# A change to a kernel

A Trainium2 kernel in Tile. Each change is traced through the code before it is run; then its result is given, and at the end why.

## The inputs

From the reference program:

~~~python
kernel_name = 'mk_prb_d2_jaxref_r8_4bf721'
~~~

The reference program's inputs, by name, type and shape:

~~~text
L0_attn_x: float32 [2, 1024, 512]
L0_attn_Wqkv: float32 [512, 384]
L0_attn_bqkv: float32 [384]
L0_attn_Wo: float32 [128, 512]
L0_attn_bo: float32 [512]
L0_ffn_W_res: float32 [16, 512]
L0_ffn_W_pre: float32 [4, 512]
L0_ffn_W_post: float32 [4, 512]
L0_ffn_H_res_base: float32 [4, 4]
L0_ffn_H_pre_base: float32 [4]
L0_ffn_H_post_base: float32 [4]
L0_ffn_gate: float32 [1]
L0_ffn_W_branch: float32 [128, 128]
L1_attn_Wq: float32 [4096, 512]
L1_attn_Wk_down: float32 [256, 512]
L1_attn_Wv_down: float32 [256, 512]
L1_attn_Wk_up: float32 [1024, 256]
L1_attn_Wv_up: float32 [1024, 256]
L1_attn_Wo: float32 [512, 4096]
L1_ffn_weight: float32 [512, 512]
L1_ffn_lora_A: float32 [8, 512, 16]
L1_ffn_lora_B: float32 [8, 16, 512]
L1_ffn_gw1: float32 [32, 512]
L1_ffn_gb1: float32 [32]
L1_ffn_ln_gamma: float32 [32]
L1_ffn_ln_beta: float32 [32]
L1_ffn_gw2: float32 [8, 32]
L1_ffn_gb2: float32 [8]
~~~

## The kernel

This version passes the check below. Parts that the changes do not touch are left out, as marked.

~~~python
import itertools
import math
from contextlib import ExitStack
import concourse.bass as bass
import concourse.tile as tile
from concourse import mybir
from concourse._compat import with_exitstack
F16 = mybir.dt.float16
F32 = mybir.dt.float32
AF = mybir.ActivationFunctionType
ALU = mybir.AluOpType
AX = mybir.AxisListType
PSUM = bass.MemoryType.PSUM
P = 128
S = 1024
NB = 2
NT = S // P
H = 512
NC = H // P
NH = 32
NG = 8
NEG = -1e+30
CAPACITY = 768.0
LN_EPS = 1e-5
RMS_EPS = 1.1920929e-07
FB, HB, PB, LB, XB = 4, 4, 3, 3, 4
LG = ((0, 1, 2, 3), (4, 5, 6, 7))
MP = (1, 3, 6, 7)
NP = (1, 3, 5, 7)
LP = ((0, 1, 2, 4, 5, 6, 7), (0,))
F0 = (((0, 1, 2, 3), (4, 5, 6, 7)), (range(0, 8),))
FP = ((0, 2, 0, 2, 0, 2, 0, 2), (1, 1, 1, 1, 1, 1, 1, 1))
X1 = 4
SH = 4
SK0, SKN, MX0 = 1, 120, 18
QA, QB, QNA, QNB, AA, AB = 0, 4, 4, 4, 6, 14
WA, WB, KV, KVN, LQ, LW = 12, 16, 4, 13, 5, 5
BS, BP, BV = 4, 3, 1
CQ, CV = (0, 1), (1, 0)
PSCALE = 16384.0
@with_exitstack
def tile_model(ctx: ExitStack, tc: tile.TileContext, out: bass.AP, a: dict):
    nc = tc.nc
    V, A, G = nc.vector, nc.scalar, nc.gpsimd
    const = ctx.enter_context(tc.tile_pool(name="const", bufs=1))
    sb = ctx.enter_context(tc.tile_pool(name="sb", bufs=2))
    ps = ctx.enter_context(tc.tile_pool(name="ps", bufs=2, space=PSUM))
    count = [0]
    def T(tag, shape, dt=F32, bufs=None):
        count[0] += 1
        kw = {} if bufs is None else {"bufs": bufs}
        return sb.tile(shape, dt, tag=tag, name=f"{tag}_{count[0]}", **kw)
    def C(name, shape, dt=F32):
        return const.tile(shape, dt, tag=name, name=name)
    def PP(shape=(P, 512)):
        count[0] += 1
        return ps.tile(list(shape), F32, tag="pp", name=f"pp_{count[0]}", bufs=BP)
    def bc(ap, axis, n):
        return ap.unsqueeze(axis).to_broadcast(
            [*ap.shape[:axis], n, *ap.shape[axis:]])
    PASSES = ((0, 0), (0, 1), (1, 0))
    def mm3(dst, pairs):
        n = len(pairs)
        for i, (lhs, rhs) in enumerate(pairs):
            for j, (l, r) in enumerate(PASSES):
                nc.tensor.matmul(dst, lhs(l), rhs(r),
                                 start=(i == 0 and j == 0),
                                 stop=(i == n - 1 and j == 2))
    def split_pool(stage, hl_hi, hl_lo, scale):
        G.tensor_scalar(stage, stage, scale, 1.0, ALU.mult, ALU.mult)
        G.tensor_scalar(hl_hi, stage, 1.0, 1.0, ALU.mult, ALU.mult)
        G.tensor_tensor(hl_lo, stage, hl_hi, ALU.subtract)
    def split_dve(src, hl_hi, hl_lo, scale):
        V.tensor_scalar(hl_hi, src, scale, None, ALU.mult)
        V.scalar_tensor_tensor(hl_lo, src, scale, hl_hi, ALU.mult, ALU.subtract)
    def evac(src, hl_hi, hl_lo, scale):
        A.activation(hl_hi, src, AF.Copy, scale=scale)
        return V.scalar_tensor_tensor(hl_lo, src, scale, hl_hi, ALU.mult, ALU.subtract)
    A.preload_act_table_set("natural_log_exp_and_others")
    mask = C("mask", [P, 512])
    G.memset(mask, 0.0)
    G.affine_select(mask[:, 384:512], mask[:, 384:512], [[-1, P]],
                    ALU.is_ge, NEG, base=0, channel_multiplier=1)
    ones = C("ones", [P, P], F16)
    G.memset(ones, 1.0)
# ... lines 86 to 89 left out
    def load_x(b):
        for t in range(NT):
            acc[b, t] = C(f"acc{b}_{t}", [P, H])
            nc.sync.dma_start(acc[b, t], a["x"][(b * NT + t) * P:(b * NT + t + 1) * P, :])
    load_x(0)
    w0 = T("cmp", [P, NC * 2 * S], F16, bufs=1)
    cut = [0]
    def part0(*shape):
        n = math.prod(shape)
        v = w0[:, cut[0]:cut[0] + n]
        cut[0] += n
        return v
    wqk0 = part0(NC, 2, 256).rearrange("p (c l n) -> p c l n", c=NC, l=2)
    wv0 = part0(NC, 2, 152).rearrange("p (c l n) -> p c l n", c=NC, l=2)
    wb0 = part0(2, P).rearrange("p (l n) -> p l n", l=2)
    wo0 = T("wo", [P, 2, H], F16, bufs=4)
    st_v = T("P", [P, NC, 152], bufs=PB)
    nc.sync.dma_start(st_v.rearrange("p c n -> p (c n)"), a["Wvr"])
    consts = C("consts", [P, 385])
    nc.sync.dma_start(consts, a["consts"].partition_broadcast(P))
    base24, gate, gb1 = consts[:, 0:24], consts[:, 24:25], consts[:, 25:57]
    gam, bet, gb2 = consts[:, 57:89], consts[:, 89:121], consts[:, 121:129]
    gw2 = consts[:, 129:385]
    st_qk = T("P", [P, NC, 256], bufs=PB)
    nc.sync.dma_start(st_qk.rearrange("p c n -> p (c n)"), a["Wqk"])
    bqkv = C("bqkv", [P, 3])
    nc.sync.dma_start(bqkv, a["bqkv"])
    st_o = T("P", [P, 5 * P], bufs=PB)
    nc.sync.dma_start(st_o, a["Wbo"])
    bo_st = T("Q", [1, H], bufs=2)
    nc.sync.dma_start(bo_st, a["bo"].unsqueeze(0))
    bo = T("wo", [1, 2, H], F16, bufs=4)
    row = C("row", [1, P], F16)
    G.memset(row, 32.0)
    gs = C("gs", [P, 2])
    def split_w0a():
        evac(st_v[:, :, 128:152], wv0[:, :, 0, 128:152], wv0[:, :, 1, 128:152], 256.0)
        evac(st_v[:, :, 0:128], wv0[:, :, 0, 0:128], wv0[:, :, 1, 0:128], 8.0)
    def split_w0b():
        evac(st_qk, wqk0[:, :, 0, :], wqk0[:, :, 1, :], 8.0)
        A.activation(bqkv, bqkv, AF.Copy, scale=32.0)
        split_pool(st_o[:, 0:P], wb0[:, 0], wb0[:, 1], 32.0)
        split_pool(st_o[:, P:], wo0[:, 0], wo0[:, 1], 32.0)
        split_pool(bo_st, bo[:, 0], bo[:, 1], 32.0)
        A.activation(gs[:, 1:2], gate, AF.Exp, scale=-1.0)
        V.tensor_scalar(gs[:, 0:1], gs[:, 1:2], 1.0, 4.0, ALU.add, ALU.mult)
        V.reciprocal(gs[:, 0:1], gs[:, 0:1])
        V.tensor_tensor(gs[:, 1:2], gs[:, 1:2], gs[:, 0:1], ALU.mult)
    last_pool, last_row, last_T = [None], [None], [None]
    last_hi, last_lo, last_hm = [None], [None], [None]
    def after(*insts):
        st = ExitStack()
        for i in insts:
            st.enter_context(tc.issue_after(i.ins))
        return st
    def rsqrt(y, ve, tag):
        t = T(tag, list(ve.shape), bufs=2)
        A.activation(t, ve, AF.Ln)
        A.activation(y, t, AF.Exp, scale=-0.5)
        V.tensor_tensor(t, y, y, ALU.mult)
        V.tensor_tensor(t, t, ve, ALU.mult)
        V.tensor_scalar(t, t, -0.5, 1.5, ALU.mult, ALU.add)
        V.tensor_tensor(y, y, t, ALU.mult)
    def layernorm(b, tag):
        mv = C(f"mv{tag}{b}", [P, NT, 2])
        rs = C(f"rs{tag}{b}", [P, 3, NT])
        return mv, rs
    def layernorm_tiles(b, mv, rs, ts):
        ve = T("ve", [P, NT], bufs=2)
        sl = slice(ts[0], ts[-1] + 1)
        for t in ts:
            st = T("bnst", [P, 6], bufs=2)
            V.bn_stats(st, acc[b, t])
            V.bn_aggr(mv[:, t, :], st)
        V.tensor_scalar(ve[:, sl], mv[:, sl, 1], LN_EPS, None, ALU.add)
        rsqrt(rs[:, 0, sl], ve[:, sl], "rs")
        V.tensor_scalar(rs[:, 2, sl], rs[:, 0, sl], 4.0, None, ALU.mult)
        V.scalar_tensor_tensor(rs[:, 1, sl], mv[:, sl, 0], -1.0, rs[:, 2, sl],
                               ALU.mult, ALU.mult)
    def normed_T(b, mv, rs, t, dst, pool, tags=(("f2k", FB), ("h2k", HB))):
        xn = T(tags[0][0], [P, NC, P], bufs=tags[0][1])
        xf = xn.rearrange("p c d -> p (c d)")
        hl = T(tags[1][0], [P, NC, 2, P], F16, bufs=tags[1][1])
        if pool == 2:
            A.activation(xf, acc[b, t], AF.Identity, scale=rs[:, 2, t:t + 1], bias=rs[:, 1, t:t + 1])
        elif pool:
            G.tensor_scalar(xf, acc[b, t], rs[:, 2, t:t + 1], rs[:, 1, t:t + 1], ALU.mult, ALU.add)
        else:
            V.tensor_scalar(xf, acc[b, t], rs[:, 2, t:t + 1], rs[:, 1, t:t + 1], ALU.mult, ALU.add)
        last_hi[0] = A.activation(hl[:, :, 0, :], xn, AF.Copy)
        eng = G if pool else V
        lo = eng.tensor_tensor(hl[:, :, 1, :], xn, hl[:, :, 0, :], ALU.subtract)
        (last_pool if pool else last_lo)[0] = lo
        last_T[0] = nc.sync.dma_start_transpose(dst, hl.rearrange("p c l d -> p (c l d)"))
    def proj_T(w, xT, half):
        p = PP()
        sl = slice(4 * half, 4 * half + 4)
        mm3(p, [(lambda l, c=c: w(c, l), lambda r, c=c: xT[:, sl, 2 * c + r, :])
                for c in range(NC)])
        return p
    def rows_scores(Q, K, i, causal):
        W = P * (i + 1) if causal else S
        pieces = [(0, W)] if W <= 512 else [(0, W // 2), (W // 2, W // 2)]
        got = []
        for o, w in pieces:
            count[0] += 1
            pt = ps.tile([P, 512], F32, tag="s", name=f"s_{count[0]}", bufs=BS)
            mm3(pt[:, :w], [(lambda l: Q[:, l, i * P:(i + 1) * P],
                             lambda r: K[:, r, o:o + w])])
            got.append((o, w, pt))
        return got
    def rows_exp(pieces, causal, scale):
        W = pieces[-1][0] + pieces[-1][1]
        Pm = T("P", [P, S], bufs=PB)
        nm = T("nm", [P, 2], bufs=4)
        last = None
        for k, (o, w, pt) in enumerate(pieces):
            first = 1.0e30 if last is None else last
            if causal and o + w == W:
                last_row[0] = V.tensor_tensor_reduce(Pm[:, o:o + w], pt[:, :w], mask[:, 512 - w:],
                                       -scale, first, ALU.add, ALU.min,
                                       nm[:, k:k + 1])
            else:
                last_row[0] = V.tensor_scalar(Pm[:, o:o + w], pt[:, :w], -scale, first,
                                ALU.mult, ALU.min, accum_out=nm[:, k:k + 1])
            last = nm[:, k:k + 1]
        r = T("r", [P, 2], bufs=4)
        A.activation(Pm[:, :W], Pm[:, :W], AF.Exp, bias=last, scale=-1.0,
                     accum_out=r[:, 0:1])
        return Pm, r, W
    def rows_hi(Pm, r, W, pool):
        V.reciprocal(r[:, 1:2], r[:, 0:1])
        A.activation(r[:, 1:2], r[:, 1:2], AF.Copy, scale=PSCALE)
        hl = T("Phl", [P, NT, 2, P], F16, bufs=LB)
        p3 = Pm[:, :W].rearrange("p (j k) -> p j k", k=P)
        if pool:
            A.activation(Pm[:, :W], Pm[:, :W], AF.Copy, scale=r[:, 1:2])
            A.activation(hl[:, :W // P, 0, :], p3, AF.Copy)
        else:
            A.activation(hl[:, :W // P, 0, :], p3, AF.Copy, scale=r[:, 1:2])
        return hl
    def rows_lo(Pm, r, W, pool, hl, dst):
        n = W // P
        p3 = Pm[:, :W].rearrange("p (j k) -> p j k", k=P)
        if pool:
            G.tensor_tensor(hl[:, :n, 1, :], p3, hl[:, :n, 0, :], ALU.subtract)
        else:
            V.scalar_tensor_tensor(hl[:, :n, 1, :], p3, r[:, 1:2], hl[:, :n, 0, :],
                                   ALU.mult, ALU.subtract)
        nc.sync.dma_start_transpose(dst[:, 0:2 * n, :],
                                    hl[:, :n].rearrange("p j l k -> p (j l k)"))
    pending = []
    def row_step(Q, K, i, causal, scale, dst, pool):
        if Q is not None:
            pieces = rows_scores(Q, K, i, causal)
        if pending:
            *what, d = pending.pop()
            old = (*what, rows_hi(*what), d)
        else:
            old = None
        if Q is not None:
            pending.append((*rows_exp(pieces, causal, scale), pool, dst()))
        if old:
            rows_lo(*old)
    def attn_out(Vh, PT, half, causal):
        count[0] += 1
        p = ps.tile([P, 4, P], F32, tag="av", name=f"av_{count[0]}", bufs=BV)
        nj = 4 * half + 4 if causal else NT
        for j in range(nj):
            q0 = max(0, j - 4 * half) if causal else 0
            for k, (l, r) in enumerate(PASSES):
                nc.tensor.matmul(p[:, q0:, :], Vh(j, l), PT[:, q0:, 2 * j + r, :],
                                 start=(j == 0 and k == 0),
                                 stop=(j == nj - 1 and k == 2))
        return p
    SC0 = 1.0 / (math.sqrt(128.0) * 1024.0)
    logit, Hm, sk = {}, {}, {}
    def front0(b):
        mv, rs = layernorm(b, "a")
        xT = T("xT", [P, NT, 2 * NC, P], F16, bufs=1)
        for ts in F0[b]:
            layernorm_tiles(b, mv, rs, ts)
            for t in ts:
                if b == 0:
                    tags = ("AO", 8), (("h2k", HB), ("wo", 4))[t % 2]
                    normed_T(b, mv, rs, t, xT[:, t], FP[b][t], tags)
                    if t == X1:
                        with tc.issue_after(last_T[0].ins):
                            load_x(1)
                else:
                    normed_T(b, mv, rs, t, xT[:, t], FP[b][t])
            if b == 0 and ts[0] == 0:
                split_w0a()
        lead = [x[0] for x in (last_pool, last_hi, last_lo)]
# ... lines 284 to 291 left out
        Vh = T("V", [P, NT, 2, P], F16, bufs=2)
# ... lines 293 to 306 left out
        hh = C(f"hh{b}", [P, NT, 2, 4])
# ... lines 308 to 319 left out
        Q = T("Q", [P, 2, S], F16, bufs=2)
        K = T("K", [P, 2, S], F16, bufs=2)
        for half in range(2):
            sl = slice(512 * half, 512 * half + 512)
            for k, dst in ((0, Q), (1, K)):
                p = proj_T(lambda c, l: wqk0[:, c, l, k * P:(k + 1) * P], xT, half)
                if CQ[b]:
                    qf = T("f2k", [P, 512], bufs=FB)
                    A.activation(qf, p, AF.Identity, bias=bqkv[:, k:k + 1])
                    A.activation(dst[:, 0, sl], qf, AF.Copy)
                    G.tensor_tensor(dst[:, 1, sl], qf, dst[:, 0, sl], ALU.subtract)
                    continue
                A.activation(dst[:, 0, sl], p, AF.Identity, bias=bqkv[:, k:k + 1])
                V.scalar_tensor_tensor(dst[:, 1, sl], p, bqkv[:, k:k + 1],
                                       dst[:, 0, sl], ALU.add, ALU.subtract)
        return Q, K, Vh, xT, hh, rs
    def branch0(b, xT, hh):
        y4s = []
        for t in range(NT):
            p = PP((P, 4, P))
            for n in range(4):
                mm3(p[:, n], [(lambda l: xT[:, t, 2 * n + l, :], lambda r: wb0[:, r, :])])
            y4 = T("AO", [P, 4, P], bufs=8)
            for n in range(4):
                A.activation(y4[:, n], p[:, n], AF.Copy, scale=hh[:, t, 0, n:n + 1])
            y4s.append(y4)
        return y4s
    def branch0_add(b, t, y4, hh):
        G.tensor_tensor(y4[:, 0:2], y4[:, 0:2], y4[:, 2:4], ALU.add)
        y = T("y", [P, P], bufs=2)
        G.tensor_tensor(y, y4[:, 0], y4[:, 1], ALU.add)
        G.tensor_tensor(y4, bc(y, 1, 4), bc(hh[:, t, 1, :], 2, P), ALU.mult)
        af = acc[b, t]
        G.tensor_tensor(af, af, y4.rearrange("p i c -> p (i c)"), ALU.add)
    def attn0_rows(b, half, Q, K):
        PT = T("PTb", [P, 4, 2 * NT, P], F16, bufs=1)
        for i in range(4 * half, 4 * half + 4):
            row_step(Q, K, i, False, SC0, lambda: PT[:, i % 4], i in LP[b])
        row_step(None, None, None, None, None, None, None)
        return PT
    def attn0_out(b, half, Vh, PT):
        p = attn_out(lambda j, l: Vh[:, j, l, :], PT, half, False)
        p = p.rearrange("p a b -> p (a b)")
        ao = T("f2k", [P, 512], bufs=FB)
        bv = bqkv[:, 2:3]
        A.activation(ao, p, AF.Identity, bias=bv, scale=1.0 / PSCALE)
        hl = T("wo", [P, 2, 512], F16, bufs=4)
        A.activation(hl[:, 0], ao, AF.Copy)
        G.tensor_tensor(hl[:, 1], ao, hl[:, 0], ALU.subtract)
        for q in range(4):
            t = 4 * half + q
            p = PP()
            for r in range(2):
                nc.tensor.matmul(p, row, bo[:, r], start=(r == 0), stop=False)
            for k, (l, r) in enumerate(PASSES):
                nc.tensor.matmul(p, hl[:, l, q * P:(q + 1) * P], wo0[:, r, :],
                                 start=False, stop=(k == 2))
            V.scalar_tensor_tensor(acc[b, t], p, 1.0 / 1024.0, acc[b, t], ALU.mult, ALU.add)
    def sinkhorn(b, lg, lo=0, hi=NT):
# ... lines 379 to 390 left out
        def over_i(x):
            return bc(x, 2, 4)
        def over_j(x):
            return bc(f1(x), 2, 4)
# ... lines 395 to 421 left out
        E = V if b == 0 else G
# ... lines 423 to 442 left out
        for n in range(4):
            last_hm[0] = V.tensor_scalar(Hb[:, :, n, n], Hb[:, :, n, n], gs[:, 1:2], None, ALU.add)
    def mix0(b, t, rs, pool):
        xr = T("xr", [P, H], bufs=XB)
        with after(t0):
# ... lines 448 to 450 left out
        for j in range(NC):
            xj = xr[:, j * P:(j + 1) * P]
            if pool:
                m = T("f2k", [P, H], bufs=FB)
                for i in range(NC):
                    A.activation(m[:, i * P:(i + 1) * P], xj, AF.Copy, scale=Hm[b][:, t, i, j:j + 1])
                G.tensor_tensor(acc[b, t], acc[b, t], m, ALU.add)
                continue
            for i in range(NC):
                d = acc[b, t][:, i * P:(i + 1) * P]
                V.scalar_tensor_tensor(d, xj, Hm[b][:, t, i, j:j + 1], d, ALU.mult, ALU.add)
    SC1 = 1.0 / (math.sqrt(128.0) * 128.0)
    xT1, cmp, last_lat = {}, {}, [None]
    def lat_weights():
        wl = T("PTa", [P, 4, 2, NC, P], F16, bufs=1)
        for mc in range(4):
            st = T("f2k", [P, NC, P], bufs=FB)
            nc.gpsimd.dma_start(st, a["Wlat"][mc])
            split_pool(st, wl[:, mc, 0], wl[:, mc, 1], 32.0)
        return wl
    def lat_block(b, wl, th):
        return proj_T(lambda c, l: wl[:, l, c, :], xT1[b], th)
    def lat_evac(b, mc, th, p):
        cm = cmp[b]
        for hh in range(2):
            h = 2 * mc + hh
            for par in range(2):
                src = p[hh * 64:hh * 64 + 64, :].rearrange("p (m a e) -> p e a m", a=4, e=2)[:, par]
                dst = cm[par * 64:par * 64 + 64, :, :, h * P + 64 * th:h * P + 64 * th + 64]
                last_lat[0] = evac(src, dst[:, :, 0, :], dst[:, :, 1, :], 0.125)
    def latents(b, wl=None):
        cmp[b] = T("cmp", [P, NC, 2, S], F16, bufs=1)
        if wl is not None:
            for th in range(2):
                for mc in range(4):
                    lat_evac(b, mc, th, lat_block(b, wl[:, mc], th))
            return
        for mc in range(4):
            st = T("f2k", [P, NC, P], bufs=FB)
            nc.gpsimd.dma_start(st, a["Wlat"][mc])
            w1 = T("wq", [P, 2, NC, P], F16, bufs=2)
            split_pool(st, w1[:, 0], w1[:, 1], 32.0)
            for th in range(2):
                lat_evac(b, mc, th, lat_block(b, w1, th))
    def load_w(tag, src, scale, bufs):
        st = T("f2k", [P, 512], bufs=FB)
        nc.gpsimd.dma_start(st, src)
        hl = T(tag, [P, 2, 512], F16, bufs=bufs)
        split_pool(st, hl[:, 0], hl[:, 1], scale)
        return hl
    def kv(b, g):
        w = load_w("h2k", a["Wup"][g], 32.0, HB).rearrange("p l (s c d) -> p l s c d", s=2, c=2)
        cm = cmp[b]
        K = T("K", [P, 2, S], F16, bufs=2)
        for half in range(2):
            sl = slice(512 * half, 512 * half + 512)
            p = PP()
            mm3(p, [(lambda l, c=c: w[:, l, 0, c, :],
                     lambda r, c=c: cm[:, c, r, sl]) for c in range(2)])
            evac(p, K[:, 0, sl], K[:, 1, sl], 1.0 / 64.0)
        Vh = T("V", [P, 2, NT, P], F16, bufs=2)
        for half in range(2):
            p = PP((P, 4, P))
            for q in range(4):
                t = 4 * half + q
                mm3(p[:, q], [(lambda l, c=c: cm[:, 2 + c, l, t * P:(t + 1) * P],
                               lambda r, c=c: w[:, r, 1, c, :]) for c in range(2)])
            sl = slice(4 * half, 4 * half + 4)
            evac(p, Vh[:, 0, sl], Vh[:, 1, sl], 1.0 / 64.0)
        return K, Vh
    def qproj_w(b, h):
        return load_w("wq", a["Wq"][h], 32.0, 2).rearrange("p l (c d) -> p l c d", c=NC)
    def qproj(b, w, Q, half):
        p = proj_T(lambda c, l: w[:, l, c, :], xT1[b], half)
        sl = slice(512 * half, 512 * half + 512)
        evac(p, Q[:, 0, sl], Q[:, 1, sl], 0.125)
    def wo_block(b, t, AOs, wos, last):
        p = PP()
        q0 = (t % 4) * P
        mm3(p, [(lambda l, q=q: AOs[q][:, l, q0:q0 + P],
                 lambda r, q=q: wos[q][:, r, :]) for q in range(4)])
        V.scalar_tensor_tensor(acc[b, t], p, 1.0 / 256.0, acc[b, t], ALU.mult, ALU.add)
        if last:
            nc.scalar.dma_start(out[(b * NT + t) * P:(b * NT + t + 1) * P, :], acc[b, t])
    def head_av(Vh, PT, half):
        p = attn_out(lambda j, l: Vh[:, l, j, :], PT, half, True)
        ao = T("AO", [P, 2, 512], F16, bufs=8)
        evac(p.rearrange("p a b -> p (a b)"), ao[:, 0], ao[:, 1], 1.0 / PSCALE)
        return ao
    def layer1_attn(start, extra):
        N = NB * NH
        fill = {}
        def at(h, s, f):
            h, s = h + s // NT, s % NT
            fill.setdefault((h, s), []).append(f)
        kvs, Qs, PTs, AOs, wos, qw = {}, {}, {}, {}, {}, {}
        def load_q(h):
            qw[h] = qproj_w(h // NH, h % NH)
        def q_half(h, half):
            if half == 0:
                Qs[h] = T("Q", [P, 2, S], F16, bufs=2)
            qproj(h // NH, qw[h], Qs[h], half)
        def av(h, half):
            AOs[h, half] = head_av(kvs[h // 4][1], PTs[h, half], half)
        def load_wo(h):
            n = h % NH
            wos[h] = load_w("wo", a["WoT"][n * P:(n + 1) * P, :], 32.0, 4)
        def wo(g, t):
            hs = range(4 * g, 4 * g + 4)
            wo_block(g // NG, t, [AOs[h, t // 4] for h in hs], [wos[h] for h in hs],
                     g % NG == NG - 1)
        def kv_next(g):
            kvs[g] = kv(g // NG, g % NG)
        kv_next(0)
        load_q(0)
        q_half(0, 0)
        q_half(0, 1)
        start()
        load_q(1)
        for h in range(N):
            new = (h + 1) % NH == 0
            if h + 2 < N:
                at(h, LQ, lambda h=h: load_q(h + 2))
            if h + 1 < N:
                at(h, QNA if new else QA, lambda h=h: q_half(h + 1, 0))
                at(h, QNB if new else QB, lambda h=h: q_half(h + 1, 1))
            at(h, AA, lambda h=h: av(h, 0))
            at(h, AB, lambda h=h: av(h, 1))
            if h % 4 == 2 and h + 2 < N:
                at(h, KVN if h % NH == NH - 2 else KV, lambda h=h: kv_next(h // 4 + 1))
            if h % 4 == 3:
                g = h // 4
                for t in range(4):
                    at(h, WA + t, lambda g=g, t=t: wo(g, t))
                for t in range(4):
                    at(h, WB + t, lambda g=g, t=t: wo(g, 4 + t))
                for q in range(4):
                    at(h, LW - q, lambda q=q, g=g: load_wo(4 * g + q))
        for k, fs in extra.items():
            fill[k] = fs + fill.get(k, [])
        for h in range(N + 2):
            for s in range(NT):
                if h < N:
                    if s == 0:
                        PTs[h, 0] = T("PTa", [P, 4, NT, P], F16, bufs=1)
                    if s == 4:
                        PTs[h, 1] = T("PTb", [P, 4, 2 * NT, P], F16, bufs=1)
                    row_step(Qs[h], kvs[h // 4][0], s, True, SC1,
                             lambda: PTs[h, s // 4][:, s % 4], False)
                elif pending:
                    row_step(None, None, None, None, None, None, None)
                for f in fill.pop((h, s), []):
                    f()
        assert not fill
    ohs, wts = {}, {}
    def gating_w():
        st = T("f2k", [P, NC, 32], bufs=FB)
        nc.gpsimd.dma_start(st, a["gw1T"])
        hl = C("gw1", [P, NC, 2, 32], F16)
        split_dve(st, hl[:, :, 0, :], hl[:, :, 1, :], 32.0)
        return hl
    def gating(b, gw1, xts):
        p = PP((P, NT, 32))
        for t in range(NT):
            xt = xts(t)
            mm3(p[:, t], [(lambda l, c=c: xt[:, 2 * c + l, :],
                           lambda r, c=c: gw1[:, c, r, :]) for c in range(NC)])
        h = T("f2k", [P, NT, 32], bufs=FB)
        sq = T("f2k", [P, NT, 32], bufs=FB)
        m = T("gm", [P, NT], bufs=1)
        rs = T("grs", [P, NT], bufs=1)
        V.scalar_tensor_tensor(h, p, 1.0 / 128.0, bc(gb1, 1, NT), ALU.mult, ALU.add)
        V.tensor_reduce(m, h, AX.X, ALU.add)
        V.tensor_scalar(m, m, 1.0 / 32.0, None, ALU.mult)
        V.tensor_tensor(h, h, bc(m, 2, 32), ALU.subtract)
        V.tensor_tensor(sq, h, h, ALU.mult)
        V.tensor_reduce(m, sq, AX.X, ALU.add)
        V.tensor_scalar(m, m, 1.0 / 32.0, LN_EPS, ALU.mult, ALU.add)
        rsqrt(rs, m, "rs")
        V.tensor_tensor(h, h, bc(rs, 2, 32), ALU.mult)
        V.tensor_tensor(h, h, bc(gam, 1, NT), ALU.mult)
        V.tensor_tensor(h, h, bc(bet, 1, NT), ALU.add)
        V.tensor_scalar(h, h, 0.0, None, ALU.max)
        gt = T("gt", [P, NT, 8], bufs=1)
        for e in range(8):
            V.tensor_tensor(sq, h, bc(gw2[:, e * 32:(e + 1) * 32], 1, NT), ALU.mult)
            V.tensor_reduce(gt[:, :, e], sq, AX.X, ALU.add)
        V.tensor_tensor(gt, gt, bc(gb2, 1, NT), ALU.add)
        oh = C(f"oh{b}", [P, NT, 2, 8])
        tv = T("tv", [P, 2, NT], bufs=1)
        eq = T("eq", [P, NT, 8], bufs=1)
        for k in range(2):
            V.tensor_reduce(tv[:, k], gt, AX.X, ALU.max)
            V.tensor_tensor(eq, gt, bc(tv[:, k], 2, 8), ALU.is_equal)
            V.tensor_tensor(eq, eq, bc(pm, 1, NT), ALU.mult)
            V.tensor_reduce(m, eq, AX.X, ALU.max)
            V.tensor_tensor(oh[:, :, k, :], eq, bc(m, 2, 8), ALU.is_equal)
            if k == 0:
                V.scalar_tensor_tensor(gt, oh[:, :, 0, :], NEG, gt, ALU.mult, ALU.add)
        tg = C(f"tg{b}", [P, 2, NT])
        V.tensor_tensor(tg[:, 1], tv[:, 1], tv[:, 0], ALU.subtract)
        A.activation(tg[:, 1], tg[:, 1], AF.Exp)
        V.tensor_scalar(m, tg[:, 1], 1.0, None, ALU.add)
        V.reciprocal(tg[:, 0], m)
        V.tensor_tensor(tg[:, 1], tg[:, 1], tg[:, 0], ALU.mult)
        cs = T("cs", [P, 16], bufs=2)
        V.tensor_reduce(cs, oh.rearrange("p t k e -> p (k e) t"), AX.X, ALU.add)
        ch = C(f"ch{b}", [P, 16], F16)
        V.tensor_copy(ch, cs)
        ohs[b] = (oh, tg, ch)
# ... lines 661 to 675 left out
    ffw = {}
    def ffn_w():
        w = T("cmp", [P, 6, 2, H], F16, bufs=1)
        parts = [(a["WmT"][c * P:(c + 1) * P, :], 64.0) for c in range(NC)]
        parts += [(a["loraA"], 4.0), (a["loraB"], 16.0)]
        for k, (src, scale) in enumerate(parts):
            st = T("f2k", [P, H], bufs=FB)
            nc.gpsimd.dma_start(st, src)
            split_pool(st, w[:, k, 0], w[:, k, 1], scale)
            ffw["ABCDEF"[k]] = w[:, k]
    def ffn_block(b, t):
        xT = xT1[b]
        pa = PP()
        la = ffw["E"].rearrange("p l (c d) -> p l c d", c=NC)
        mm3(pa[:, :P], [(lambda l, c=c: xT[:, t, 2 * c + l, :],
                         lambda r, c=c: la[:, r, c, :]) for c in range(NC)])
        tw = T("tw", [P, 8, 16], bufs=2)
        V.scalar_tensor_tensor(tw, pa[:, :P].rearrange("p (e r) -> p e r", r=16), 1.0 / 16.0,
                               bc(wts[b][:, t, :], 2, 16), ALU.mult, ALU.mult)
        hl = T("twhl", [P, 2, P], F16, bufs=2)
        split_dve(tw.rearrange("p e r -> p (e r)"), hl[:, 0], hl[:, 1], 1.0)
        tT = T("twT", [P, 2, P], F16, bufs=2)
        nc.sync.dma_start_transpose(tT, hl.rearrange("p l d -> p (l d)"))
        p = PP()
        mm3(p, [(lambda l, c=c: xT[:, t, 2 * c + l, :],
                 lambda r, c=c: ffw["ABCD"[c]][:, r, :]) for c in range(NC)]
            + [(lambda l: tT[:, l, :], lambda r: ffw["F"][:, r, :])])
        V.scalar_tensor_tensor(acc[b, t], p, 1.0 / 256.0, acc[b, t], ALU.mult, ALU.add)
# ... lines 704 to 706 left out
    for _ in itertools.zip_longest(*[sinkhorn(0, logit[0], lo, lo + SH)
                                     for lo in range(0, NT, SH)]):
# ... lines 709 to 711 left out
        wl = lat_weights()
    y4s = branch0(0, *f0[0][3:5])
    for t in range(NT):
        branch0_add(0, t, y4s[t], f0[0][4])
    for half in range(2):
        attn0_out(0, half, f0[0][2], attn0_rows(0, half, *f0[0][:2]))
    f0[1] = front0(1)
    y4s = branch0(1, *f0[1][3:5])
    def attn0_1():
        for half in range(2):
            with after(hm0):
                PT = attn0_rows(1, half, *f0[1][:2])
            attn0_out(1, half, f0[1][2], PT)
    def new_xT(b):
        xT1[b] = T("xT", [P, NT, 2 * NC, P], F16, bufs=1)
    def xT_tile(b, t, pool):
        normed_T(b, *ln1[b], t, xT1[b][:, t], pool)
    def tile_of(b, t):
        d = T("h2k", [P, 2 * NC, P], F16, bufs=HB)
        normed_T(b, *ln1[b], t, d, True)
        return d
# ... lines 733 to 741 left out
    with tc.issue_after(last_pool[0].ins):
        for t in range(NT):
            branch0_add(1, t, y4s[t], f0[1][4])
    gw1 = gating_w()
    chain = sinkhorn(1, logit[1])
    with tc.issue_after(last_lat[0].ins):
        next(chain)
    def late_norm():
        ln1[1] = layernorm(1, "b")
        layernorm_tiles(1, *ln1[1], range(NT))
    extra = {}
    def put(h, s, f):
        extra.setdefault((h + s // NT, s % NT), []).append(f)
    def chain_step():
        with tc.issue_after(last_row[0].ins):
            next(chain, None)
    for k in range(51):
        put(0, SK0 + k * SKN // 51, chain_step)
    for t in range(NT):
        put(MX0, 4 * t, lambda t=t: mix0(1, t, f0[1][5], True))
    put(MX0 + 4, 1, late_norm)
    put(2, 0, lambda: gating(0, gw1, lambda t: xT1[0][:, t]))
    put(MX0 + 6, 0, lambda: gating(1, gw1, lambda t: tile_of(1, t)))
    put(MX0 + 8, 0, weights_of)
    put(30, 4, lambda: new_xT(1))
    for t in range(NT):
        put(30, 4 + t // 2, lambda t=t: xT_tile(1, t, t % 2 == 1))
    put(31, 1, lambda: latents(1))
    for b in range(NB):
        put(32 * b + 28, 0, ffn_w)
        for t in range(NT):
            put(32 * b + 29, t, lambda b=b, t=t: ffn_block(b, t))
    layer1_attn(attn0_1, extra)
def kernel(**inputs):
    import numpy as np
    import concourse.bacc as bacc
    from concourse.bass_utils import run_bass_kernel_spmd
    g = {k: np.asarray(v) for k, v in inputs.items()}
    c = np.ascontiguousarray
    kd = g["L1_attn_Wk_down"].reshape(NG, 32, H)
    vd = g["L1_attn_Wv_down"].reshape(NG, 32, H)
    lat = np.concatenate([kd, vd], axis=1).reshape(4, P, NC, P)
    res = np.concatenate([g["L0_ffn_W_res"], g["L0_ffn_W_pre"], g["L0_ffn_W_post"]]).T
    up = np.stack([g["L1_attn_Wk_up"].reshape(NG, P, 2, P),
                   g["L1_attn_Wv_up"].reshape(NG, P, 2, P)])
    arrays = {
        "x": g["L0_attn_x"].reshape(NB * S, H),
        "Wvr": np.concatenate([g["L0_attn_Wqkv"][:, 256:384], res], axis=1)
        .reshape(NC, P, 152).transpose(1, 0, 2).reshape(P, -1),
        "Wqk": g["L0_attn_Wqkv"][:, 0:256].reshape(NC, P, 256).transpose(1, 0, 2).reshape(P, -1),
        "bqkv": g["L0_attn_bqkv"].reshape(3, P).T,
        "Wbo": np.concatenate([g["L0_ffn_W_branch"], g["L0_attn_Wo"]], axis=1),
        "bo": g["L0_attn_bo"],
        "consts": np.concatenate([g[n].reshape(-1) for n in (
            "L0_ffn_H_res_base", "L0_ffn_H_pre_base", "L0_ffn_H_post_base", "L0_ffn_gate",
            "L1_ffn_gb1", "L1_ffn_ln_gamma", "L1_ffn_ln_beta", "L1_ffn_gb2", "L1_ffn_gw2")]),
        "Wq": g["L1_attn_Wq"].reshape(NH, P, NC, P).transpose(0, 3, 2, 1).reshape(NH, P, H),
        "Wlat": lat.transpose(0, 3, 2, 1),
        "Wup": up.transpose(1, 4, 0, 3, 2).reshape(NG, P, H),
        "WoT": g["L1_attn_Wo"].T,
        "WmT": g["L1_ffn_weight"].T,
        "loraA": g["L1_ffn_lora_A"].transpose(1, 0, 2).reshape(NC, P, P).transpose(1, 0, 2).reshape(P, H),
        "loraB": g["L1_ffn_lora_B"].reshape(P, H),
        "gw1T": g["L1_ffn_gw1"].reshape(32, NC, P).transpose(2, 1, 0),
    }
    nc = bacc.Bacc("TRN2", target_bir_lowering=False, num_devices=1)
    feed, aps = {}, {}
    for name, v in arrays.items():
        feed[f"in_{name}"] = c(v)
        aps[name] = nc.dram_tensor(f"in_{name}", feed[f"in_{name}"].shape, F32,
                                   kind="ExternalInput").ap()
    out = nc.dram_tensor("out_0", (NB * S, H), F32, kind="ExternalOutput").ap()
    with tile.TileContext(nc, schedule_with_timeline_sim=True) as tc:
        tile_model(tc, out, aps)
    r = run_bass_kernel_spmd(nc, [feed], core_ids=[0])
    return r.results[0]["out_0"].reshape(NB, S, H)
~~~

## The check

Each version is built for the chip and then run in the instruction-level simulator with its race detector on. The run must end, and the outputs must be finite and agree with the reference within bounds. A version can fail by a data race, a semaphore race, a deadlock, NaN or inf, wrong values, a read of memory that it has not written, or a refusal by the build. The simulator fills memory that was never written with NaN and refuses most reads of bytes that still belong to an earlier tile. Tile gives a tile its slot at its first write; tiles of one tag take their slots in the order in which the code first writes them, while other ready work may be reordered; a deadlock over slots is found when the kernel is built.

## Change 1, to the kernel above

~~~diff
--- before.py
+++ after.py
@@ -23,7 +23,9 @@
 CAPACITY = 768.0
 LN_EPS = 1e-5
 RMS_EPS = 1.1920929e-07
-FB, HB, PB, LB, XB = 4, 4, 3, 3, 4
+FB, HB, PB, LB, XB = 4, 3, 3, 3, 2
+QR = 32
+NR = P // QR
 LG = ((0, 1, 2, 3), (4, 5, 6, 7))
 MP = (1, 3, 6, 7)
 NP = (1, 3, 5, 7)
@@ -33,8 +35,8 @@
 X1 = 4
 SH = 4
 SK0, SKN, MX0 = 1, 120, 18
-QA, QB, QNA, QNB, AA, AB = 0, 4, 4, 4, 6, 14
-WA, WB, KV, KVN, LQ, LW = 12, 16, 4, 13, 5, 5
+AVD, WOD = 5, 9
+KVN, QN, QNN, QH = 16, 18, 24, 1
 BS, BP, BV = 4, 3, 1
 CQ, CV = (0, 1), (1, 0)
 PSCALE = 16384.0
@@ -77,9 +79,9 @@
         A.activation(hl_hi, src, AF.Copy, scale=scale)
         return V.scalar_tensor_tensor(hl_lo, src, scale, hl_hi, ALU.mult, ALU.subtract)
     A.preload_act_table_set("natural_log_exp_and_others")
-    mask = C("mask", [P, 512])
+    mask = C("mask", [P, 512], mybir.dt.bfloat16)
     G.memset(mask, 0.0)
-    G.affine_select(mask[:, 384:512], mask[:, 384:512], [[-1, P]],
+    G.affine_select(mask[:, 512 - QR:512], mask[:, 512 - QR:512], [[-4, QR]],
                     ALU.is_ge, NEG, base=0, channel_multiplier=1)
     ones = C("ones", [P, P], F16)
     G.memset(ones, 1.0)
@@ -102,7 +104,7 @@
     wqk0 = part0(NC, 2, 256).rearrange("p (c l n) -> p c l n", c=NC, l=2)
     wv0 = part0(NC, 2, 152).rearrange("p (c l n) -> p c l n", c=NC, l=2)
     wb0 = part0(2, P).rearrange("p (l n) -> p l n", l=2)
-    wo0 = T("wo", [P, 2, H], F16, bufs=4)
+    wo0 = T("wo", [P, 2, H], F16, bufs=6)
     st_v = T("P", [P, NC, 152], bufs=PB)
     nc.sync.dma_start(st_v.rearrange("p c n -> p (c n)"), a["Wvr"])
     consts = C("consts", [P, 385])
@@ -118,7 +120,7 @@
     nc.sync.dma_start(st_o, a["Wbo"])
     bo_st = T("Q", [1, H], bufs=2)
     nc.sync.dma_start(bo_st, a["bo"].unsqueeze(0))
-    bo = T("wo", [1, 2, H], F16, bufs=4)
+    bo = T("wo", [1, 2, H], F16, bufs=6)
     row = C("row", [1, P], F16)
     G.memset(row, 32.0)
     gs = C("gs", [P, 2])
@@ -187,15 +189,13 @@
         mm3(p, [(lambda l, c=c: w(c, l), lambda r, c=c: xT[:, sl, 2 * c + r, :])
                 for c in range(NC)])
         return p
-    def rows_scores(Q, K, i, causal):
-        W = P * (i + 1) if causal else S
+    def rows_scores(q, K, W):
         pieces = [(0, W)] if W <= 512 else [(0, W // 2), (W // 2, W // 2)]
         got = []
         for o, w in pieces:
             count[0] += 1
             pt = ps.tile([P, 512], F32, tag="s", name=f"s_{count[0]}", bufs=BS)
-            mm3(pt[:, :w], [(lambda l: Q[:, l, i * P:(i + 1) * P],
-                             lambda r: K[:, r, o:o + w])])
+            mm3(pt[:, :w], [(q, lambda r: K[:, r, o:o + w])])
             got.append((o, w, pt))
         return got
     def rows_exp(pieces, causal, scale):
@@ -217,51 +217,48 @@
         A.activation(Pm[:, :W], Pm[:, :W], AF.Exp, bias=last, scale=-1.0,
                      accum_out=r[:, 0:1])
         return Pm, r, W
-    def rows_hi(Pm, r, W, pool):
+    def rows_pad(W):
+        n = -(-W // P)
+        hl = T("Phl", [P, 2 * S], F16, bufs=LB)[:, :2 * n * P].rearrange("p (l k) -> p l k", l=2)
+        if W < n * P:
+            G.memset(hl[:, :, W:], 0.0)
+        return hl
+    def rows_hi(Pm, r, W, pool, hl):
         V.reciprocal(r[:, 1:2], r[:, 0:1])
         A.activation(r[:, 1:2], r[:, 1:2], AF.Copy, scale=PSCALE)
-        hl = T("Phl", [P, NT, 2, P], F16, bufs=LB)
-        p3 = Pm[:, :W].rearrange("p (j k) -> p j k", k=P)
         if pool:
             A.activation(Pm[:, :W], Pm[:, :W], AF.Copy, scale=r[:, 1:2])
-            A.activation(hl[:, :W // P, 0, :], p3, AF.Copy)
+            A.activation(hl[:, 0, :W], Pm[:, :W], AF.Copy)
         else:
-            A.activation(hl[:, :W // P, 0, :], p3, AF.Copy, scale=r[:, 1:2])
-        return hl
+            A.activation(hl[:, 0, :W], Pm[:, :W], AF.Copy, scale=r[:, 1:2])
     def rows_lo(Pm, r, W, pool, hl, dst):
-        n = W // P
-        p3 = Pm[:, :W].rearrange("p (j k) -> p j k", k=P)
         if pool:
-            G.tensor_tensor(hl[:, :n, 1, :], p3, hl[:, :n, 0, :], ALU.subtract)
+            G.tensor_tensor(hl[:, 1, :W], Pm[:, :W], hl[:, 0, :W], ALU.subtract)
         else:
-            V.scalar_tensor_tensor(hl[:, :n, 1, :], p3, r[:, 1:2], hl[:, :n, 0, :],
+            V.scalar_tensor_tensor(hl[:, 1, :W], Pm[:, :W], r[:, 1:2], hl[:, 0, :W],
                                    ALU.mult, ALU.subtract)
-        nc.sync.dma_start_transpose(dst[:, 0:2 * n, :],
-                                    hl[:, :n].rearrange("p j l k -> p (j l k)"))
+        nc.sync.dma_start_transpose(dst, hl.rearrange("p l k -> p (l k)"))
     pending = []
-    def row_step(Q, K, i, causal, scale, dst, pool):
-        if Q is not None:
-            pieces = rows_scores(Q, K, i, causal)
+    def row_step(q=None, K=None, W=None, causal=None, scale=None, dst=None, pool=None):
+        if q is not None:
+            pieces = rows_scores(q, K, W)
+        old = None
         if pending:
-            *what, d = pending.pop()
-            old = (*what, rows_hi(*what), d)
-        else:
-            old = None
-        if Q is not None:
-            pending.append((*rows_exp(pieces, causal, scale), pool, dst()))
+            old = pending.pop()
+            rows_hi(*old[:5])
+        if q is not None:
+            pending.append((*rows_exp(pieces, causal, scale), pool, rows_pad(W), dst))
         if old:
             rows_lo(*old)
-    def attn_out(Vh, PT, half, causal):
+    def out_tile():
         count[0] += 1
-        p = ps.tile([P, 4, P], F32, tag="av", name=f"av_{count[0]}", bufs=BV)
-        nj = 4 * half + 4 if causal else NT
+        return ps.tile([P, 512], F32, tag="av", name=f"av_{count[0]}", bufs=BV)
+    def attn_out(p, Vh, PT, nj):
         for j in range(nj):
-            q0 = max(0, j - 4 * half) if causal else 0
             for k, (l, r) in enumerate(PASSES):
-                nc.tensor.matmul(p[:, q0:, :], Vh(j, l), PT[:, q0:, 2 * j + r, :],
+                nc.tensor.matmul(p, Vh(j, l), PT[:, r * nj + j].rearrange("p a b -> p (a b)"),
                                  start=(j == 0 and k == 0),
                                  stop=(j == nj - 1 and k == 2))
-        return p
     SC0 = 1.0 / (math.sqrt(128.0) * 1024.0)
     logit, Hm, sk = {}, {}, {}
     def front0(b):
@@ -271,7 +268,7 @@
             layernorm_tiles(b, mv, rs, ts)
             for t in ts:
                 if b == 0:
-                    tags = ("AO", 8), (("h2k", HB), ("wo", 4))[t % 2]
+                    tags = ("wq", 4), (("h2k", HB), ("wo", 6))[t % 2]
                     normed_T(b, mv, rs, t, xT[:, t], FP[b][t], tags)
                     if t == X1:
                         with tc.issue_after(last_T[0].ins):
@@ -339,31 +336,37 @@
             p = PP((P, 4, P))
             for n in range(4):
                 mm3(p[:, n], [(lambda l: xT[:, t, 2 * n + l, :], lambda r: wb0[:, r, :])])
-            y4 = T("AO", [P, 4, P], bufs=8)
+            y4 = T("wq", [P, 4, P], bufs=4)
             for n in range(4):
                 A.activation(y4[:, n], p[:, n], AF.Copy, scale=hh[:, t, 0, n:n + 1])
-            y4s.append(y4)
+            G.tensor_tensor(y4[:, 0:2], y4[:, 0:2], y4[:, 2:4], ALU.add)
+            y = T("ysum", [P, P], bufs=8)
+            G.tensor_tensor(y, y4[:, 0], y4[:, 1], ALU.add)
+            y4s.append(y)
         return y4s
     def branch0_add(b, t, y4, hh):
-        G.tensor_tensor(y4[:, 0:2], y4[:, 0:2], y4[:, 2:4], ALU.add)
-        y = T("y", [P, P], bufs=2)
-        G.tensor_tensor(y, y4[:, 0], y4[:, 1], ALU.add)
+        y = y4
+        y4 = T("f2k", [P, 4, P], bufs=FB)
         G.tensor_tensor(y4, bc(y, 1, 4), bc(hh[:, t, 1, :], 2, P), ALU.mult)
         af = acc[b, t]
         G.tensor_tensor(af, af, y4.rearrange("p i c -> p (i c)"), ALU.add)
     def attn0_rows(b, half, Q, K):
-        PT = T("PTb", [P, 4, 2 * NT, P], F16, bufs=1)
+        PTs = []
         for i in range(4 * half, 4 * half + 4):
-            row_step(Q, K, i, False, SC0, lambda: PT[:, i % 4], i in LP[b])
-        row_step(None, None, None, None, None, None, None)
-        return PT
-    def attn0_out(b, half, Vh, PT):
-        p = attn_out(lambda j, l: Vh[:, j, l, :], PT, half, False)
-        p = p.rearrange("p a b -> p (a b)")
+            if i % 2 == 0:
+                PTs.append(T("PT", [P, 2 * NT, 2, P], F16, bufs=3))
+            row_step(lambda l: Q[:, l, i * P:(i + 1) * P], K, S, False, SC0, PTs[-1][:, :, i % 2],
+                     i in LP[b])
+        row_step()
+        return PTs
+    def attn0_out(b, half, Vh, PTs):
+        p = out_tile()
+        for k in range(2):
+            attn_out(p[:, 256 * k:256 * k + 256], lambda j, l: Vh[:, j, l, :], PTs[k], NT)
         ao = T("f2k", [P, 512], bufs=FB)
         bv = bqkv[:, 2:3]
         A.activation(ao, p, AF.Identity, bias=bv, scale=1.0 / PSCALE)
-        hl = T("wo", [P, 2, 512], F16, bufs=4)
+        hl = T("wo", [P, 2, 512], F16, bufs=6)
         A.activation(hl[:, 0], ao, AF.Copy)
         G.tensor_tensor(hl[:, 1], ao, hl[:, 0], ALU.subtract)
         for q in range(4):
@@ -462,7 +465,7 @@
     SC1 = 1.0 / (math.sqrt(128.0) * 128.0)
     xT1, cmp, last_lat = {}, {}, [None]
     def lat_weights():
-        wl = T("PTa", [P, 4, 2, NC, P], F16, bufs=1)
+        wl = T("PT", [P, 4, 2, NC, P], F16, bufs=3)
         for mc in range(4):
             st = T("f2k", [P, NC, P], bufs=FB)
             nc.gpsimd.dma_start(st, a["Wlat"][mc])
@@ -488,7 +491,7 @@
         for mc in range(4):
             st = T("f2k", [P, NC, P], bufs=FB)
             nc.gpsimd.dma_start(st, a["Wlat"][mc])
-            w1 = T("wq", [P, 2, NC, P], F16, bufs=2)
+            w1 = T("wq", [P, 2, NC, P], F16, bufs=4)
             split_pool(st, w1[:, 0], w1[:, 1], 32.0)
             for th in range(2):
                 lat_evac(b, mc, th, lat_block(b, w1, th))
@@ -499,17 +502,21 @@
         split_pool(st, hl[:, 0], hl[:, 1], scale)
         return hl
     def kv(b, g):
-        w = load_w("h2k", a["Wup"][g], 32.0, HB).rearrange("p l (s c d) -> p l s c d", s=2, c=2)
-        cm = cmp[b]
-        K = T("K", [P, 2, S], F16, bufs=2)
-        for half in range(2):
+        got = {}
+        def load():
+            w = load_w("h2k", a["Wup"][g], 32.0, HB)
+            got["w"] = w.rearrange("p l (s c d) -> p l s c d", s=2, c=2)
+            got["K"] = T("K", [P, 2, S], F16, bufs=2)
+            got["V"] = T("V", [P, 2, NT, P], F16, bufs=2)
+        def keys(half):
+            w, K, cm = got["w"], got["K"], cmp[b]
             sl = slice(512 * half, 512 * half + 512)
             p = PP()
             mm3(p, [(lambda l, c=c: w[:, l, 0, c, :],
                      lambda r, c=c: cm[:, c, r, sl]) for c in range(2)])
             evac(p, K[:, 0, sl], K[:, 1, sl], 1.0 / 64.0)
-        Vh = T("V", [P, 2, NT, P], F16, bufs=2)
-        for half in range(2):
+        def values(half):
+            w, Vh, cm = got["w"], got["V"], cmp[b]
             p = PP((P, 4, P))
             for q in range(4):
                 t = 4 * half + q
@@ -517,91 +524,94 @@
                                lambda r, c=c: w[:, r, 1, c, :]) for c in range(2)])
             sl = slice(4 * half, 4 * half + 4)
             evac(p, Vh[:, 0, sl], Vh[:, 1, sl], 1.0 / 64.0)
-        return K, Vh
-    def qproj_w(b, h):
-        return load_w("wq", a["Wq"][h], 32.0, 2).rearrange("p l (c d) -> p l c d", c=NC)
-    def qproj(b, w, Q, half):
+        fs = [load] + [lambda f=f, h=h: f(h) for f in (keys, values) for h in range(2)]
+        return got, fs
+    def qproj(b, w, Q, hh, half):
         p = proj_T(lambda c, l: w[:, l, c, :], xT1[b], half)
-        sl = slice(512 * half, 512 * half + 512)
-        evac(p, Q[:, 0, sl], Q[:, 1, sl], 0.125)
-    def wo_block(b, t, AOs, wos, last):
+        evac(p, Q[:, 0, :, hh], Q[:, 1, :, hh], 0.125)
+    def wo_block(b, t, ao, wos, last):
         p = PP()
-        q0 = (t % 4) * P
-        mm3(p, [(lambda l, q=q: AOs[q][:, l, q0:q0 + P],
-                 lambda r, q=q: wos[q][:, r, :]) for q in range(4)])
+        mm3(p, [(lambda l, h=h: ao[:, l, :, h],
+                 lambda r, h=h: wos[h][:, r, :]) for h in range(4)])
         V.scalar_tensor_tensor(acc[b, t], p, 1.0 / 256.0, acc[b, t], ALU.mult, ALU.add)
         if last:
             nc.scalar.dma_start(out[(b * NT + t) * P:(b * NT + t + 1) * P, :], acc[b, t])
-    def head_av(Vh, PT, half):
-        p = attn_out(lambda j, l: Vh[:, l, j, :], PT, half, True)
-        ao = T("AO", [P, 2, 512], F16, bufs=8)
-        evac(p.rearrange("p a b -> p (a b)"), ao[:, 0], ao[:, 1], 1.0 / PSCALE)
+    def group_av(Vh, PT, c, k, p):
+        attn_out(p[:, 256 * k:256 * k + 256], lambda j, l: Vh[:, l, j, :], PT, c + 1)
+        if k == 0:
+            return None
+        ao = T("ao", [P, 2, P, 4], F16, bufs=2)
+        hi, lo = [ao[:, l].rearrange("p q h -> p (q h)") for l in range(2)]
+        evac(p, hi, lo, 1.0 / PSCALE)
         return ao
     def layer1_attn(start, extra):
-        N = NB * NH
+        N, NS = NB * NG, S // QR
         fill = {}
-        def at(h, s, f):
-            h, s = h + s // NT, s % NT
-            fill.setdefault((h, s), []).append(f)
-        kvs, Qs, PTs, AOs, wos, qw = {}, {}, {}, {}, {}, {}
-        def load_q(h):
-            qw[h] = qproj_w(h // NH, h % NH)
-        def q_half(h, half):
-            if half == 0:
-                Qs[h] = T("Q", [P, 2, S], F16, bufs=2)
-            qproj(h // NH, qw[h], Qs[h], half)
-        def av(h, half):
-            AOs[h, half] = head_av(kvs[h // 4][1], PTs[h, half], half)
-        def load_wo(h):
-            n = h % NH
-            wos[h] = load_w("wo", a["WoT"][n * P:(n + 1) * P, :], 32.0, 4)
-        def wo(g, t):
-            hs = range(4 * g, 4 * g + 4)
-            wo_block(g // NG, t, [AOs[h, t // 4] for h in hs], [wos[h] for h in hs],
-                     g % NG == NG - 1)
-        def kv_next(g):
-            kvs[g] = kv(g // NG, g % NG)
-        kv_next(0)
-        load_q(0)
-        q_half(0, 0)
-        q_half(0, 1)
+        def at(g, s, f):
+            g, s = g + s // NS, s % NS
+            fill.setdefault((g, s), []).append(f)
+        kvs, Qs, PTs, avs, aos, wos, qw = [{} for _ in range(7)]
+        def load_q(g, hh):
+            n = 4 * (g % NG) + hh
+            qw[g, hh] = load_w("wq", a["Wq"][n], 32.0, 4).rearrange("p l (c d) -> p l c d", c=NC)
+        def q_unit(g, u):
+            half, hh = divmod(u, 4)
+            if hh == 0:
+                Qs[g, half] = T("Q", [P, 2, S // 2, 4], F16, bufs=2)
+            qproj(g // NG, qw[g, hh], Qs[g, half], hh, half)
+        def load_wo(g, hh):
+            n = 4 * (g % NG) + hh
+            wos[g, hh] = load_w("wo", a["WoT"][n * P:(n + 1) * P, :], 32.0, 6)
+        def av(g, c, k):
+            if k == 0:
+                avs[g, c] = out_tile()
+            aos[g, c] = group_av(kvs[g]["V"], PTs[g, 2 * c + k], c, k, avs[g, c])
+        def wo(g, c):
+            wo_block(g // NG, c, aos[g, c], [wos[g, h] for h in range(4)], g % NG == NG - 1)
+        kvs[0], fs = kv(0, 0)
+        for f in fs:
+            f()
+        for hh in range(4):
+            load_q(0, hh)
+        for u in range(4):
+            q_unit(0, u)
         start()
-        load_q(1)
-        for h in range(N):
-            new = (h + 1) % NH == 0
-            if h + 2 < N:
-                at(h, LQ, lambda h=h: load_q(h + 2))
-            if h + 1 < N:
-                at(h, QNA if new else QA, lambda h=h: q_half(h + 1, 0))
-                at(h, QNB if new else QB, lambda h=h: q_half(h + 1, 1))
-            at(h, AA, lambda h=h: av(h, 0))
-            at(h, AB, lambda h=h: av(h, 1))
-            if h % 4 == 2 and h + 2 < N:
-                at(h, KVN if h % NH == NH - 2 else KV, lambda h=h: kv_next(h // 4 + 1))
-            if h % 4 == 3:
-                g = h // 4
-                for t in range(4):
-                    at(h, WA + t, lambda g=g, t=t: wo(g, t))
-                for t in range(4):
-                    at(h, WB + t, lambda g=g, t=t: wo(g, 4 + t))
-                for q in range(4):
-                    at(h, LW - q, lambda q=q, g=g: load_wo(4 * g + q))
+        for hh in range(4):
+            load_wo(0, hh)
+        for g in range(N):
+            if g + 1 < N:
+                new = (g + 1) % NG == 0
+                kvs[g + 1], fs = kv((g + 1) // NG, (g + 1) % NG)
+                for k, f in enumerate(fs):
+                    at(g, KVN + 2 * k if new else 1 + 4 * k, f)
+                for hh in range(4):
+                    at(g, 6 + 4 * hh, lambda g=g, hh=hh: load_q(g + 1, hh))
+                for u in range(4):
+                    at(g, QNN + 2 * u if new else QN + 4 * u, lambda g=g, u=u: q_unit(g + 1, u))
+                for hh in range(4):
+                    at(g, 34 + 2 * hh, lambda g=g, hh=hh: load_wo(g + 1, hh))
+            for u in range(4):
+                at(g, QH + 3 * u, lambda g=g, u=u: q_unit(g, 4 + u))
+            for c in range(NT):
+                for k in range(2):
+                    at(g, 4 * c + 2 * k + AVD, lambda g=g, c=c, k=k: av(g, c, k))
+                at(g, 4 * c + WOD, lambda g=g, c=c: wo(g, c))
         for k, fs in extra.items():
             fill[k] = fs + fill.get(k, [])
-        for h in range(N + 2):
-            for s in range(NT):
-                if h < N:
-                    if s == 0:
-                        PTs[h, 0] = T("PTa", [P, 4, NT, P], F16, bufs=1)
-                    if s == 4:
-                        PTs[h, 1] = T("PTb", [P, 4, 2 * NT, P], F16, bufs=1)
-                    row_step(Qs[h], kvs[h // 4][0], s, True, SC1,
-                             lambda: PTs[h, s // 4][:, s % 4], False)
+        for g in range(N + 1):
+            for s in range(NS):
+                if g < N:
+                    c, r = divmod(s, NR)
+                    if r % 2 == 0:
+                        PTs[g, s // 2] = T("PT", [P, 2 * (c + 1), 2, P], F16, bufs=3)
+                    Qt, q0 = Qs[g, s // (NS // 2)], s % (NS // 2) * QR
+                    row_step(lambda l: Qt[:, l, q0:q0 + QR].rearrange("p q h -> p (q h)"),
+                             kvs[g]["K"], QR * (s + 1), True, SC1, PTs[g, s // 2][:, :, r % 2], False)
                 elif pending:
-                    row_step(None, None, None, None, None, None, None)
-                for f in fill.pop((h, s), []):
+                    row_step()
+                for f in fill.pop((g, s), []):
                     f()
-        assert not fill
+        assert not fill, sorted(fill)
     ohs, wts = {}, {}
     def gating_w():
         st = T("f2k", [P, NC, 32], bufs=FB)
@@ -751,7 +761,8 @@
         layernorm_tiles(1, *ln1[1], range(NT))
     extra = {}
     def put(h, s, f):
-        extra.setdefault((h + s // NT, s % NT), []).append(f)
+        s += NT * h
+        extra.setdefault((s // (S // QR), s % (S // QR)), []).append(f)
     def chain_step():
         with tc.issue_after(last_row[0].ins):
             next(chain, None)
@@ -763,14 +774,15 @@
     put(2, 0, lambda: gating(0, gw1, lambda t: xT1[0][:, t]))
     put(MX0 + 6, 0, lambda: gating(1, gw1, lambda t: tile_of(1, t)))
     put(MX0 + 8, 0, weights_of)
-    put(30, 4, lambda: new_xT(1))
+    put(28, 11, lambda: new_xT(1))
     for t in range(NT):
-        put(30, 4 + t // 2, lambda t=t: xT_tile(1, t, t % 2 == 1))
-    put(31, 1, lambda: latents(1))
-    for b in range(NB):
-        put(32 * b + 28, 0, ffn_w)
-        for t in range(NT):
-            put(32 * b + 29, t, lambda b=b, t=t: ffn_block(b, t))
+        put(28, 11 + t // 2, lambda t=t: xT_tile(1, t, t % 2 == 1))
+    put(28, 15, lambda: latents(1))
+    put(26, 2, ffn_w)
+    put(58, 2, ffn_w)
+    for t in range(NT):
+        put(26, 8 + t, lambda t=t: ffn_block(0, t))
+        put(60, 2 * t, lambda t=t: ffn_block(1, t))
     layer1_attn(attn0_1, extra)
 def kernel(**inputs):
     import numpy as np
~~~

### Trace

1. Hunks in order.
 - Constants: HB 4→3, XB 4→2, new QR=32, NR=4, new step offsets.
 - `mask`: bf16, pattern `[[-4, QR]]` on its last 32 columns.
 - Tags: "wo" 4→6 slots; "wq" 2→4; "AO" gone, replaced by "wq", "ao" (2) and "ysum" (8); "PTa"/"PTb" become "PT" (3); "Q" gets a larger tile.
 - `rows_*`, `row_step`: hi and lo stored as two planes of n·128 columns, padded by a Pool memset; strided transpose destination.
 - `attn_out`: 256-column halves of one "av" bank.
 - `branch0`: sum moved forward; `branch0_add` uses "f2k".
 - `kv`, `qproj`, `wo_block`, `layer1_attn`: a row block is now 32 queries × 4 heads.
 - `put` and the ffn, xT and latent placements are renumbered to 32 steps per group.

2. Mask. Partition p holds query p//4 of the block. The value p − 4k ≥ 0 keeps k ≤ p//4, which is causal inside the 32 diagonal keys. At s=0, W=32 and `mask[:, 480:]` is exactly that region. At s=16, W=544 gives pieces of 272; the last reads `mask[:, 240:]`, zeros and then the diagonal. At s=31, w=512 reads all of it. −1e30 is finite in bf16, and the output `Pm` stays fp32. The mask operand is SBUF and the scores are the one PSUM tensor input, as the PSUM page of the Trainium skill requires.

3. Is every byte of `hl` written before the transpose? At s=0, n=1, the view is [P,2,128]: `G.memset(hl[:, :, W:], 0.0)` fills columns 32..127 of both planes, `rows_hi` writes plane 0 columns 0..31 and `rows_lo` plane 1. At s=3, W=128 and no pad is needed. At s=17, W=576, n=5, pad 576..639. At s=31 no pad. Layer 0 has W=1024, n=8, no pad. The pending tuple is (Pm, r, W, pool, hl, dst); `rows_hi(*old[:5])` and `rows_lo(*old)` fit their signatures. Fully covered.

4. Chunk order. The transpose input is (l k), so chunk l·n+j goes to `PTs[..][:, :, r % 2]`, shape [P,2n,P]. The tile is [P, 2*(c+1), 2, P] and n = ceil(32(s+1)/128) = c+1 for all four s of one c, so the shapes agree. `PT[:, r * nj + j]` with nj=c+1 selects plane r, key block j and 256 contiguous columns. Layer 0 uses nj=8 against [P,16,2,P]. Is a strided destination legal? The partition is dim 0, the inner run is 128 elements, the second position starts 256 bytes in, the dtype is 2 bytes and SP issues it. The DMA page's stated transpose constraints (SBUF destination, 2-byte dtype, 32-byte alignment) hold; no stated rule demands contiguous chunks, so some builder risk remains.

5. Do two accumulation groups in the "av" bank harm each other? k=0 writes columns 0..255 and ends with `stop` before k=1 starts in columns 256..511. The second start clears bits for the whole bank but not data, by the PSUM page, and no matmul adds to the first half afterwards. The evac follows both. With BV=1, the c tile lives from step 4c+5 to 4c+7 and the next starts at 4c+9. Closed.

6. PT slots (3). Tile m is first written when `row_step` 2m+1 flushes row 2m, and is complete at step 2m+2. `av` reads it at 2m+5, since AVD=5. Tile m+3 is first written at 2m+7. Layer 0 for b=0 shares the tag with `wl`, leaving two slots; each half uses two tiles, and `attn0_out` reads them before the next half's tiles. `wl` is written earlier in code order and depends on none of them. No cycle.

7. Q. `Qs[g,1]` is first written at (g,1), when `Qs[g-1,1]` was last read at (g-1,31); unit 7 finishes at (g,10), before s=16 reads it. `Qs[g+1,0]` begins at (g,18), after the last read of `Qs[g,0]` at (g,15), and ends at (g,30). Before `start()`, layer 0's batch-1 Q and `Qs[0,0]` fill the two slots; the next Q comes after `start()`. Storage is (query, head); `q0 = s % 16 * 32` spans 0..480. The lambda over `Qt` is called at once inside `rows_scores`.

8. wq (4 slots). `load_q(g+1,hh)` runs at 6+4hh; the old hh weight is last read at 1+3hh. Values 6,10,14,18 against 1,4,7,10: free each time. At (7,15), `latents(1)` takes w1 tiles while (8,0), (8,1), (8,2) are live. One slot remains and the four w1 tiles pass through it in turn, each finished by its own matmuls; slots come from a free pool, so no wait on a later reader forms. `load_q(8,3)` follows at 18, before the first unit at 24.

9. K, V and h2k. Normal loads: `load` at 1, keys 5 and 9, values 13 and 17. K(g+2) is written from (g+1,5), after K(g) ends at (g,31). V(g) is last read at (g+1,3) and V(g+2) first written at (g+1,13). For h2k=3, the `tile_of` run at 24·8=192=(6,0) meets no live kv weight: the previous ended at (5,17) and the next loads at (6,1). Per tile it needs only `hl` and `d`. `xT_tile` at (7,11..14) precedes `load` at (7,16).

10. wo (6 slots). Group g+1 loads at (g+1, 2,4,6,8); the first two fill six slots. `wo(g,7)` is at step 37 = (g+1,5), before the third load at 6. `wo(g+1,0)` is at 9, with all four present. In `start()`, `wo0`, `bo` and the `hl` tiles fit in six.

11. Output layout. PSUM column 256k+128a+b is query 32(2k+a)+b//4, head b%4, matching `ao` "p (q h)". `ao[:, l, :, h]` is 128 queries of head h against `wos[h]`. ao(c) is written at 4c+7 and read at 4c+9; bufs=2 suffices.

12. Batch change. Does `new_xT(1)` replace data still needed? It is at (7,11); the last layer-0-batch query unit is at (7,10), and ffn blocks for b=0 are at (6,24..31). `ffn_w` at 26·8+2=(6,18) takes the single "cmp" slot after values at (6,17); `latents(1)` at (7,15) takes it after the ffn blocks; keys(8) start at 18. For b=1: `ffn_w` at (14,18), blocks at (15,2t), and the final output at (15,4t+9), always later. `weights_of` at (6,16) precedes ffn. Chain steps end near 118, mixes start at 144, `late_norm` is 177 and gating 192. All fill keys stay at or below (16,5), so the assertion holds.

13. Layer 0. ysum has 8 slots for 8 live sums; the b=0 sums are consumed before the b=1 ones. `y` feeds two Pool operands that are all SBUF. xr at two slots is allocated and used inside `mix0`; its left-out load lines are not judged.

14. Space. Per partition in KiB: Q +8, xr −4, h2k −2, wo +4, AO −16, y 0, ysum +4, ao +4, wq +4, mask −1, PT 24 against 8+16. The sum is +1 KiB, so the footprint is close to that of the version that fitted.

15. Weighing. No reachable fault appears. The riskiest new access is the transpose into the interleaved PT with zero-padded planes; step 3 covers its bytes and `PT[:, r * nj + j]` its indexing. Residual risk is builder treatment of the strided destination and slot pressure in the left-out parts. The forecast is a pass.

Verdict before the run: it passes the check (chance of passing: 82 in 100).

### Result

The version passed the check.

## Why change 1 passed

A near version deadlocked:

~~~text
DeadlockException: Deadlock detected!
Tile xT_2307_12917 (needed by I-12923, InstDmaTransposeAnt from kernel.py::185) is waiting for a slot of tag 'xT' of pool 'sb' (bufs=1); all of that tag's slots are held by xT_247_2143.
Tile h2k_2320_12953 (needed by I-12955, InstActivation from kernel.py::181) is waiting for a slot of tag 'h2k' of pool 'sb' (bufs=3); all of that tag's slots are held by h2k_2309_12919, h2k_2311_12925, h2k_2318_12947.
Tile f2k_2344_13069 (needed by I-13071, InstTensorScalarPtr from kernel.py::178) is waiting for a slot of tag 'f2k' of pool 'sb' (bufs=4); all of that tag's slots are held by f2k_2319_12952, f2k_2331_13030, f2k_2333_13036, f2k_2342_13063.
[cut]
~~~

From that version to this one:

~~~diff
--- before.py
+++ after.py
@@ -37,5 +37,5 @@
 SK0, SKN, MX0 = 1, 120, 18
 AVD, WOD = 5, 9
-KVN, QN, QH = 10, 18, 1
+KVN, QN, QNN, QH = 16, 18, 24, 1
 BS, BP, BV = 4, 3, 1
 CQ, CV = (0, 1), (1, 0)
@@ -588,5 +588,5 @@
                     at(g, 6 + 4 * hh, lambda g=g, hh=hh: load_q(g + 1, hh))
                 for u in range(4):
-                    at(g, QN + 4 * u, lambda g=g, u=u: q_unit(g + 1, u))
+                    at(g, QNN + 2 * u if new else QN + 4 * u, lambda g=g, u=u: q_unit(g + 1, u))
                 for hh in range(4):
                     at(g, 34 + 2 * hh, lambda g=g, hh=hh: load_wo(g + 1, hh))
@@ -775,8 +775,8 @@
     put(MX0 + 6, 0, lambda: gating(1, gw1, lambda t: tile_of(1, t)))
     put(MX0 + 8, 0, weights_of)
-    put(28, 0, lambda: new_xT(1))
+    put(28, 11, lambda: new_xT(1))
     for t in range(NT):
-        put(28, t // 2, lambda t=t: xT_tile(1, t, t % 2 == 1))
-    put(28, 6, lambda: latents(1))
+        put(28, 11 + t // 2, lambda t=t: xT_tile(1, t, t % 2 == 1))
+    put(28, 15, lambda: latents(1))
     put(26, 2, ffn_w)
     put(58, 2, ffn_w)
~~~

Tag "xT" has one slot, and batch 0's tile is read until `at(g, QH + 3 * u, ...)` issues the last query unit of group 7 at (7,10). Here `put(28, 11, lambda: new_xT(1))` lands on step 235, that is (7,11), and `latents(1)` on (7,15), so every reader of the old tile precedes the new one in code order.

The near version put the new tile and its first writes at (7,0) and `latents(1)` at 230 = (7,6). Units u=2 and u=3, at (7,7) and (7,10), still had to read `xT1[0]`. The message says so: xT_2307_12917 waits while xT_247_2143 holds the only slot; the waits for "h2k" and "f2k" come from `normed_T`, piled up behind that transpose.

What kept the old readers from running is likely tag "pp". Tiles of one tag are first written in code order (the task's rule), the latents' `PP()` tiles stand before those of the last two units, and their matmuls need the new xT. The part of the message printed has no "pp" line.

`KVN` moved from 10 to 16 with it: batch 1's first keys are at (7,18), after `cmp[1]` is made at (7,15). At 10 they would be at (7,12), before it.

The trace in hindsight. The forecast was right. Step 12 decided it: it sets `new_xT(1)` at (7,11) against the last unit at (7,10), and batch 0's ffn blocks at (6,24..31), which recount correctly. It did not trace the order of "pp" tiles, the likely closing link of the near version's cycle. Step 15 ranked the strided transpose as the riskiest access, while the near version broke at the xT handover. The pass settles, for the builder and simulator, step 4's doubt about the strided transpose destination and the slot pressure left open in step 15, including the left-out parts that step 13 did not judge. It does not settle the strided transpose destination for the chip.

To carry over. When work for the next batch is moved in a schedule with a single-slot tag, place the new tile after the last code-order reader of the old one, and check whether work that needs the new tile takes slots of another shared tag ahead of those readers.
